# A change to a kernel

A Trainium2 kernel in raw Bass. Each change is traced through the code before it is run; then its result is given, and at the end why.

## The inputs

From the reference program:

~~~python
kernel_name = 'mk_gnn_preln_d1_gnn_r8_4055bd'
_drawn_inputs = setup_inputs
def setup_inputs(seed: int=0):
    np.random.seed(seed)
    _w = jnp.asarray
    def _rec_inputs():
        import jax
        import jax.numpy as jnp
        _gk = jax.random.key(seed)
        x = -0.000202 + 1 * jax.random.normal(jax.random.fold_in(_gk, 1), (6250, 64), jnp.float32)
        src = jax.random.randint(jax.random.fold_in(_gk, 2), (200000,), 0, 6250, jnp.int32)
        dst = jax.random.randint(jax.random.fold_in(_gk, 3), (200000,), 0, 6250, jnp.int32)
        _o = jnp.argsort(dst, stable=True)
        src = src[_o]
        dst = dst[_o]
        edge_attr_64 = jax.random.uniform(jax.random.fold_in(_gk, 12), (200000, 64), jnp.float32, 0.0, 1)
        return (x, src, dst, edge_attr_64)
    x, src, dst, edge_attr_64 = _rec_inputs()
    def _L0_gnn_setup():
        import jax, jax.numpy as jnp
        import numpy as np
        N, E, D, K = (12500, 156250, 64, 64)
        key = jax.random.key(seed)
        ks = jax.random.split(key, 12)
        s = 1.0 / np.sqrt(D)
        return {'x': jax.random.normal(ks[0], (N, D), dtype=jnp.float32), 'i': jax.random.randint(ks[1], (E,), 0, N), 'j': jax.random.randint(ks[2], (E,), 0, N), 'rbf': jax.random.uniform(ks[3], (E, K), dtype=jnp.float32), 'Wf1': jax.random.uniform(ks[4], (D, K), jnp.float32, -s, s), 'bf1': jax.random.uniform(ks[5], (D,), jnp.float32, -s, s), 'Wf2': jax.random.uniform(ks[6], (D, D), jnp.float32, -s, s), 'bf2': jax.random.uniform(ks[7], (D,), jnp.float32, -s, s), 'Wl': jax.random.uniform(ks[8], (D, D), jnp.float32, -s, s), 'bl': jax.random.uniform(ks[9], (D,), jnp.float32, -s, s), 'gamma': jnp.ones((D,), jnp.float32), 'beta': jnp.zeros((D,), jnp.float32)}
    _L0_gnn_all = _L0_gnn_setup()
    _L0_gnn_in = {k: v for k, v in _L0_gnn_all.items() if k in ('Wf1', 'bf1', 'Wf2', 'bf2', 'Wl', 'bl', 'gamma', 'beta')}
    del _L0_gnn_all
    return {'x': x, 'src': src, 'dst': dst, 'edge_attr_64': edge_attr_64, 'L0_gnn_Wf1': _L0_gnn_in['Wf1'], 'L0_gnn_bf1': _L0_gnn_in['bf1'], 'L0_gnn_Wf2': _L0_gnn_in['Wf2'], 'L0_gnn_bf2': _L0_gnn_in['bf2'], 'L0_gnn_Wl': _L0_gnn_in['Wl'], 'L0_gnn_bl': _L0_gnn_in['bl'], 'L0_gnn_gamma': _L0_gnn_in['gamma'], 'L0_gnn_beta': _L0_gnn_in['beta']}
def setup_inputs(seed=0):
    import zlib
    import numpy as np
    out = dict(_drawn_inputs(seed))
    spreads = {'L0_gnn_gamma': (1.0, 0.2), 'L0_gnn_beta': (0.0, 0.1)}
    factors = {}
    for name, (base, spread) in spreads.items():
        noise = np.random.default_rng([zlib.crc32(name.encode()), seed]).standard_normal(out[name].shape)
        drawn = base * np.exp(spread * noise) if base else spread * noise
        out[name] = jnp.asarray(drawn.astype(out[name].dtype))
    for name, factor in factors.items():
        out[name] = (out[name] * factor).astype(out[name].dtype)
    return out
~~~

## The kernel

This version passes the check below. Parts that the changes do not touch are left out, as marked.

~~~python
from contextlib import ExitStack
import concourse.bass as bass
from concourse import mybir
ALU = mybir.AluOpType
ACT = mybir.ActivationFunctionType
AX_X = mybir.AxisListType.X
F32 = mybir.dt.float32
I32 = mybir.dt.int32
I16 = mybir.dt.int16
BF16 = mybir.dt.bfloat16
U32 = mybir.dt.uint32
P = 128
D = 64
NODES = 6250
EDGES = 200000
TILES = 8
# ... lines 17 to 24 stand in the diff
EPS = 1e-5
BATCH = 8
C_IDENT, C_MASK, C_SPARE, C_PLACE = 0, P, 2 * P, 2 * P + 1
CONST_COLS = C_PLACE + 1
# ... lines 29 to 35 stand in the diff
            return ctx.enter_context(nc.sbuf_tensor(name, shape, dt))
        def psum(name, cols=512):
            return ctx.enter_context(nc.psum_tensor(name, [P, cols], F32))
        def sem(name):
            return ctx.enter_context(nc.semaphore(name))
        def pair(make):
            return [make(u) for u in range(2)]
        rows_dram = nc.dram_tensor("id_rows", (UNITS, 2 * TILES * P), I16, kind="Internal").ap()
        wxh_dram = nc.dram_tensor("wxh_rows", (ROWS, D), F32, kind="Internal").ap()
        sums_dram = [nc.dram_tensor(f"sums{j}", (ROWS, D), F32, kind="Internal").ap() for j in range(TILES)]
        x = sb("x", [P, W, D])
        h = sb("h", [P, W, D])
        work = sb("work", [P, W, D])
        square = sb("square", [P, W, D])
        zeros = sb("zeros", [P, W * D])
        stat = sb("stat", [P, 4, W])
# ... lines 52 to 65 stand in the diff
        dst_span = sb("dst_span", [BLOCKS, 3, 2])
        dst_far = sb("dst_far", [BLOCKS, 1])
        scattered = sb("scattered", [1, 1], I32)
        window_rows = sb("window_rows", [P, 2, BLOCKS])
        eps = sb("eps", [P, 1])
        silu_first = sb("silu_first", [P, 1])
        attr = pair(lambda u: sb(f"attr{u}", [P, HALF]))
        index = pair(lambda u: sb(f"index{u}", [P, 2 * TILES], I32))
        rows = pair(lambda u: sb(f"rows{u}", [P, 2 * TILES, P], I16))
        window = pair(lambda u: sb(f"window{u}", [P, D]))
        onehot = pair(lambda u: sb(f"onehot{u}", [P, TILES, P]))
        src = pair(lambda u: sb(f"src{u}", [P, TILES]))
        hidden = pair(lambda u: sb(f"hidden{u}", [P, HALF]))
        gathered = pair(lambda u: sb(f"gathered{u}", [P, TILES, D]))
        msg = pair(lambda u: sb(f"msg{u}", [P, TILES, D]))
# ... lines 81 to 89 stand in the diff
        ps_sum = psum("ps_sum")
        ps_gather = psum("ps_gather")
        ps_turn = pair(lambda s: psum(f"ps_turn{s}"))
        ps_first = psum("ps_first")
        ps_far = psum("ps_far")
        ident = const[:, C_IDENT:C_IDENT + P]
# ... lines 96 to 104 left out
        bl = value[:, V_BL:V_BL + D]
        x_loaded = pair(lambda u: sem(f"x_loaded{u}"))
        const_loaded = sem("const_loaded")
        zeros_ready = sem("zeros_ready")
        eps_ready = sem("eps_ready")
        ln_step = sem("ln_step")
        centred = sem("centred")
        squared = sem("squared")
        variance = sem("variance")
        deviation = sem("deviation")
        h_ready = sem("h_ready")
# ... lines 116 to 118 left out
        wxh_done = sem("wxh_done")
        wxh_ready = sem("wxh_ready")
        wxh_stored = sem("wxh_stored")
        ids_loaded = sem("ids_loaded")
# ... lines 123 to 134 left out
        rows_loaded = pair(lambda u: sem(f"rows_loaded{u}"))
        window_loaded = pair(lambda u: sem(f"window_loaded{u}"))
        onehot_built = pair(lambda u: sem(f"onehot_built{u}"))
        picked = pair(lambda u: sem(f"picked{u}"))
        picked_copied = pair(lambda u: sem(f"picked_copied{u}"))
        attr_loaded = pair(lambda u: sem(f"attr_loaded{u}"))
        index_loaded = pair(lambda u: sem(f"index_loaded{u}"))
        mlp1_done = pair(lambda u: sem(f"mlp1_done{u}"))
        silu_done = pair(lambda u: sem(f"silu_done{u}"))
        src_ready = pair(lambda u: sem(f"src_ready{u}"))
        match_built = pair(lambda u: sem(f"match_built{u}"))
        spare_done = sem("spare_done")
        target_ready = pair(lambda u: sem(f"target_ready{u}"))
        filter_done = pair(lambda u: sem(f"filter_done{u}"))
        gather_done = pair(lambda u: sem(f"gather_done{u}"))
        load_go = sem("load_go")
        window_go = sem("window_go")
        gather_go = sem("gather_go")
        scatter_go = sem("scatter_go")
# ... lines 154 to 160 stand in the diff
        y_done = sem("y_done")
        normal_done = sem("normal_done")
        out_ready = sem("out_ready")
        out_stored = sem("out_stored")
        def node_rows(t):
            return t.rearrange("(p w) d -> p w d", p=P)
        BATCHES = [slice(w0, min(w0 + BATCH, W)) for w0 in range(0, W, BATCH)]
        HALVES = [slice(0, 26), slice(26, W)]
        def size(part):
# ... lines 170 to 175 stand in the diff
            with eng.If(indirect == 0):
                edges(True)
            with eng.Else():
                edges(False)
# ... lines 180 to 240 stand in the diff
            steps = [0]
            def then_next(ins):
                steps[0] += 1
                ins.then_inc(pool_step, 1)
                pool.wait_ge(pool_step, steps[0])
            nc.gpsimd.memset(eps[:], EPS).then_inc(eps_ready, 1)
            nc.gpsimd.memset(ones16[:], 1.0).then_inc(b2_ready, 1)
            nc.gpsimd.memset(zeros[:], 0.0).then_inc(zeros_ready, 1)
            def b2_split():
                pool.wait_ge(b2_loaded, 32)
                rest = b2[:]
                then_next(nc.gpsimd.memset(b2_sum[:], 0.0))
                for n in range(THIRDS):
                    then_next(nc.gpsimd.tensor_copy(b2_part[:], rest))
                    if n < THIRDS - 1:
                        then_next(nc.gpsimd.tensor_tensor(b2_rest[:], rest, b2_part[:], ALU.subtract))
                        rest = b2_rest[:]
# ... lines 258 to 311 stand in the diff
                cols = part.stop - part.start
                pool.wait_ge(normal_done, n + 1)
                then_next(nc.gpsimd.tensor_tensor(work[:, part], work[:, part],
                                                  gamma.rearrange("p (o d) -> p o d", o=1)
                                                  .to_broadcast([P, cols, D]), ALU.mult))
                nc.gpsimd.tensor_tensor(work[:, part], work[:, part], x[:, part], ALU.add).then_inc(out_ready, 1)
# ... lines 318 to 330 stand in the diff
        def project(pe, n):
            cols = size(BATCHES[n])
            pe.wait_ge(hT_ready, n + 1)
            if n >= 2:
                pe.wait_ge(wxh_ready, n - 1)
            for k in range(cols // P):
# ... lines 337 to 348 stand in the diff
                pe.wait_ge(onehot_built[u], b + 1)
                for j in range(TILES):
                    last = nc.tensor.matmul(ps_gather[:, j * D:(j + 1) * D], onehot[u][:, j], window[u][:],
# ... lines 352 to 365 stand in the diff
            for j in range(TILES):
                last = nc.tensor.matmul(ps_sum[:, j * D:(j + 1) * D], last_match[u][:, j], msg[u][:, j],
                                        start=True, stop=True)
            last.then_inc(sum_done[u], 1)
        @block.tensor
        def _(pe):
            pe.wait_ge(const_loaded, 32)
            pe.wait_ge(first_ready, 1)
            for u in range(2):
                last = nc.tensor.transpose(ps_first[:, u * BLOCKS:(u + 1) * BLOCKS],
                                           dst_first[:, u:u + 1].to_broadcast([BLOCKS, P]),
                                           ident[0:BLOCKS, 0:BLOCKS])
            last.then_inc(first_spread, 1)
            pe.wait_ge(far_ready, 1)
            nc.tensor.transpose(ps_far[0:1, 0:BLOCKS], dst_far[:], ident[0:BLOCKS, 0:BLOCKS]).then_inc(far_turned, 1)
            for n, part in enumerate(BATCHES):
                pe.wait_ge(h_ready, n + 1)
                if n >= 2:
                    pe.wait_ge(hT_ready, n - 1)
                for k in range(size(part) // P):
                    last = nc.tensor.transpose(ps_turn[n % 2][:, k * P:(k + 1) * P],
                                               flat(h[:, part.start + 2 * k:part.start + 2 * k + 2, :]), ident)
                last.then_inc(h_turned, 1)
                if n >= 1:
                    project(pe, n - 1)
            project(pe, len(BATCHES) - 1)
            pe.wait_ge(b2_ready, 2)
            pe.wait_ge(wxh_ready, len(BATCHES))
# ... lines 394 to 421 stand in the diff
            act.dma_start(b2[:], b2_in).then_inc(b2_loaded, 16)
            act.dma_start(third[:], third_in).then_inc(b2_loaded, 16)
            act.dma_start(const[:], const_in).then_inc(const_loaded, 16)
            act.dma_start(value[:], value_in).then_inc(const_loaded, 16)
            act.wait_ge(ids_loaded, 16)
            nc.scalar.copy(ids16[:], ids[:]).then_inc(ids16_ready, 1)
            for n, half in enumerate(HALVES):
                act.wait_ge(centred, n + 1)
                nc.scalar.activation(square[:, half], work[:, half], ACT.Square).then_inc(squared, 1)
            act.wait_ge(variance, 1)
            act.wait_ge(eps_ready, 1)
            nc.scalar.activation(stat[:, 3], stat[:, 2], ACT.Sqrt, bias=eps[:], scale=1.0 / D).then_inc(deviation, 1)
            for n, part in enumerate(BATCHES):
                cols = size(part)
                act.wait_ge(h_turned, n + 1)
                if n >= 2:
# ... lines 438 to 472 stand in the diff
                act.dma_start(node_rows(out)[:, BATCHES[n]], work[:, BATCHES[n]]).then_inc(out_stored, 16)
            for n, part in enumerate(BATCHES):
                act.wait_ge(variance, n + 2)
                nc.scalar.activation(stat[:, 3, part], stat[:, 2, part], ACT.Sqrt, bias=eps[:],
                                     scale=1.0 / D).then_inc(deviation, 1)
                if n >= 2:
                    store(n - 2)
            store(len(BATCHES) - 2)
            store(len(BATCHES) - 1)
            act.wait_ge(out_stored, 16 * len(BATCHES))
        @block.vector
        def _(dve):
            steps = [0]
            def then_next(ins):
                steps[0] += 1
                ins.then_inc(ln_step, 1)
                dve.wait_ge(ln_step, steps[0])
            def wide(column, n):
                return column.rearrange("p (w o) -> p w o", o=1).to_broadcast([P, n, D])
            def centre(part, y):
                then_next(nc.vector.tensor_reduce(stat[:, 0, part], y, AX_X, ALU.add))
# ... lines 494 to 504 stand in the diff
            then_next(nc.vector.scalar_tensor_tensor(out=high, in0=high, scalar=1.0 - P, in1=first,
# ... lines 506 to 518 stand in the diff
                                    place, None, ALU.add).then_inc(window_rows_ready, 1)
            dve.wait_ge(far_turned, 1)
# ... lines 521 to 551 stand in the diff
                for j in range(TILES):
                    last = nc.vector.scalar_tensor_tensor(
                        out=last_match[u][:, j], in0=rows[u][:, j, :],
# ... lines 555 to 561 stand in the diff
                    dve.wait_ge(picked_copied[u], b + 1)
                else:
                    dve.wait_ge(gather_done[u], 16 * TILES * (b + 1))
# ... lines 565 to 605 stand in the diff
                nc.vector.tensor_reduce(stat[:, 2, part], square[:, part], AX_X, ALU.add).then_inc(variance, 1)
                dve.wait_ge(deviation, n + 2)
                then_next(nc.vector.reciprocal(stat[:, 0, part], stat[:, 3, part]))
                nc.vector.tensor_tensor(work[:, part], work[:, part], wide(stat[:, 0, part], cols), ALU.mult
                                        ).then_inc(normal_done, 1)
def kernel(**inputs):
    import numpy as np
    import concourse.bacc as bacc
    from concourse.bass_utils import run_bass_kernel_spmd
    def get(name):
        return np.asarray(inputs[name])
    f32 = np.float32
    x = np.zeros((ROWS, D), f32)
    x[:NODES] = get("x")
    attr = np.zeros((UNITS * UNIT, D), f32)
    attr[:EDGES] = get("edge_attr_64")
    attr = np.ascontiguousarray(attr.reshape(UNITS, 2, HALF, D).transpose(0, 1, 3, 2)).reshape(UNITS, P, HALF)
    def by_tile(ids, fill):
        padded = fill.astype(np.int32)
        padded[:EDGES] = ids
        return padded.reshape(UNITS, 2, CHUNKS, P).transpose(0, 3, 2, 1).reshape(UNITS, P, TILES)
    places = np.arange(UNITS * UNIT)
    index = np.ascontiguousarray(np.concatenate(
        [by_tile(get("src"), NODES + places % P), by_tile(get("dst"), np.full_like(places, NODES - 1))], axis=2))
    rows = np.ascontiguousarray(index.transpose(0, 2, 1)).reshape(BLOCKS, 2, 2 * TILES, P)
    const = np.zeros((P, CONST_COLS), f32)
    const[:, C_PLACE] = np.arange(P)
    third = np.eye(THIRDS, dtype=f32)
    const[:, C_IDENT:C_IDENT + P] = np.eye(P)
    const[:, C_MASK:C_MASK + P] = np.triu(np.ones((P, P)))
    const[:, C_SPARE] = NODES + np.arange(P)
    value = np.zeros((P, VALUE_COLS), f32)
    for at, name in ((V_W1, "L0_gnn_Wf1"), (V_W2, "L0_gnn_Wf2"), (V_WL, "L0_gnn_Wl")):
        value[:D, at:at + D] = get(name).T
        value[D:, at + D:at + P] = get(name).T
    value[:, V_GAMMA:V_GAMMA + D] = get("L0_gnn_gamma")
    value[:, V_BETA:V_BETA + D] = get("L0_gnn_beta")
# ... lines 643 to 649 stand in the diff
    args = [nc.dram_tensor(name, a.shape, mybir.dt.from_np(a.dtype), kind="ExternalInput").ap()
            for name, a in arrays.items()]
    out = nc.dram_tensor("out_rows", (ROWS, D), F32, kind="ExternalOutput").ap()
    build(nc, *args, out)
    result = run_bass_kernel_spmd(nc, [arrays], core_ids=[0])
    return result.results[0]["out_rows"][:NODES]
~~~

## The check

Each version is built for the chip and then run in the instruction-level simulator with its race detector on. The run must end, and the outputs must be finite and agree with the reference within bounds. A version can fail by a data race, a semaphore race, a deadlock, NaN or inf, wrong values, a read of memory that it has not written, or a refusal by the build. The simulator fills memory that was never written with NaN and refuses most reads of bytes that still belong to an earlier tile.

## Change 1, to the kernel above

~~~diff
--- before.py
+++ after.py
@@ -17,8 +17,11 @@
 UNIT = TILES * P
 HALF = UNIT // 2
 CHUNKS = TILES // 2
-UNITS = 2 * (-(-EDGES // (2 * UNIT)))
+QUAD = 4
+UNITS = QUAD * (-(-EDGES // (QUAD * UNIT)))
+QUADS = UNITS // QUAD
 BLOCKS = UNITS // 2
+FEW = TILES // 2
 W = -(-(NODES + P) // P)
 W += W % 2
 ROWS = W * P
@@ -29,7 +32,12 @@
 V_W1, V_W2, V_WL, V_GAMMA, V_BETA, V_BL, V_B1 = 0, P, 2 * P, 3 * P, 3 * P + D, 3 * P + 2 * D, 3 * P + 3 * D
 VALUE_COLS = V_B1 + 1
 THIRDS = 3
-B2_COLS = TILES * D
+def scatters(g):
+    held = [j for j in range(TILES) if g * UNIT + (j % 2) * HALF + (j // 2) * P < EDGES]
+    few = g < QUAD or g >= UNITS - QUAD
+    return [(j, j % FEW if few else j) for j in held]
+def landings(a, g):
+    return 16 * sum(to == a for before in range(g) for _, to in scatters(before))
 def build(nc, x_in, attr_in, index_in, rows_in, third_in, const_in, value_in, b2_in, out):
     with ExitStack() as ctx:
         def sb(name, shape, dt=F32):
@@ -52,14 +60,14 @@
         hT = pair(lambda u: sb(f"hT{u}", [P, 512]))
         const = sb("const", [P, CONST_COLS])
         value = sb("value", [P, VALUE_COLS])
-        b2 = sb("b2", [THIRDS, B2_COLS])
+        b2 = sb("b2", [THIRDS, D])
         third = sb("third", [THIRDS, THIRDS])
         ones16 = sb("ones16", [THIRDS, P], BF16)
-        b2_part = sb("b2_part", [THIRDS, TILES * D], BF16)
-        b2_rest = sb("b2_rest", [THIRDS, TILES * D])
-        b2_sum = sb("b2_sum", [THIRDS, TILES * D])
-        b2_row = sb("b2_row", [THIRDS, TILES * D])
-        b2_thirds = sb("b2_thirds", [THIRDS, TILES * D], BF16)
+        b2_part = sb("b2_part", [THIRDS, D], BF16)
+        b2_rest = sb("b2_rest", [THIRDS, D])
+        b2_sum = sb("b2_sum", [THIRDS, D])
+        b2_row = sb("b2_row", [THIRDS, D])
+        b2_thirds = sb("b2_thirds", [THIRDS, D], BF16)
         ids = sb("ids", [BLOCKS, 2, 2 * TILES, P], I32)
         ids16 = sb("ids16", [BLOCKS, 2, 2 * TILES, P], I16)
         dst_first = sb("dst_first", [BLOCKS, 2])
@@ -81,9 +89,10 @@
         last_match = pair(lambda u: sb(f"last_match{u}", [P, TILES, P]))
         matches = pair(lambda u: sb(f"matches{u}", [P, TILES]))
         spare = pair(lambda u: sb(f"spare{u}", [P, TILES]))
-        target = pair(lambda u: sb(f"target{u}", [P, TILES], U32))
-        summed = pair(lambda u: sb(f"summed{u}", [P, TILES, D]))
-        parts = pair(lambda u: sb(f"parts{u}", [P, TILES, BATCH, D]))
+        target = [sb(f"target{q}", [P, TILES], U32) for q in range(QUAD)]
+        summed = [sb(f"summed{q}", [P, TILES, D]) for q in range(QUAD)]
+        parts = pair(lambda u: sb(f"parts{u}", [P, FEW, BATCH, D]))
+        more = [square[:], zeros[:].rearrange("p (w d) -> p w d", d=D)] + [sb(f"more{k}", [P, W, D])[:] for k in range(2)]
         side = pair(lambda u: sb(f"side{u}", [P, BATCH, D]))
         ps_hidden = psum("ps_hidden")
         ps_filter = psum("ps_filter")
@@ -154,7 +163,11 @@
         msg_done = sem("msg_done")
         sum_done = pair(lambda u: sem(f"sum_done{u}"))
         sum_copied = sem("sum_copied")
-        settled = [sem(f"settled{j}") for j in range(TILES)]
+        earlier_landed = sem("earlier_landed")
+        cleared = [sem(f"cleared{a}") for a in range(TILES)]
+        settled = [sem(f"settled{a}") for a in range(TILES)]
+        more_loaded = [sem(f"more_loaded{k}") for k in range(TILES - FEW)]
+        more_added = sem("more_added")
         parts_loaded = pair(lambda u: sem(f"parts_loaded{u}"))
         whole_done = sem("whole_done")
         side_done = sem("side_done")
@@ -170,6 +183,21 @@
             return (part.stop - part.start) * D
         def flat(t):
             return t.rearrange("p w d -> p (w d)")
+        def run_units(eng, step):
+            for t in range(QUAD):
+                step(t, 0)
+            with eng.Fori(0, QUADS - 2) as r:
+                for t in range(QUAD, 2 * QUAD):
+                    step(t, r)
+            for t in range(UNITS - QUAD, UNITS):
+                step(t, 0)
+        def uses(t, r):
+            return 2 * r + t // 2
+        def later_quad(t, r):
+            return t >= QUAD or not isinstance(r, int)
+        def clear(eng, a):
+            eng.dma_start(node_rows(sums_dram[a]), zeros[:].rearrange("p (w d) -> p w d", d=D)
+                          ).then_inc(cleared[a], 16)
         def choose(eng, edges):
             eng.wait_ge(way_ready, 1)
             indirect = eng.value_load(scattered[0:1, 0:1], min_val=0, max_val=1)
@@ -180,61 +208,77 @@
         block = ctx.enter_context(nc.Block())
         @block.sync
         def _(sp):
-            sp.dma_start(ids[:], rows_in).then_inc(ids_loaded, 16)
             for u in range(2):
                 sp.dma_start(x[:, HALVES[u]], node_rows(x_in)[:, HALVES[u]]).then_inc(x_loaded[u], 16)
-            def load(g, u):
+            sp.dma_start(ids[:], rows_in).then_inc(ids_loaded, 16)
+            def load(t, r=0):
+                u, g = t % 2, QUAD * r + t
                 sp.dma_start(index[u][:], index_in[g]).then_inc(index_loaded[u], 16)
                 sp.dma_start(attr[u][:], attr_in[g]).then_inc(attr_loaded[u], 16)
-            def load_rows(g, u):
+            def load_rows(t, r=0):
+                u, g = t % 2, QUAD * r + t
                 sp.dma_start(rows[u][:].rearrange("p j e -> p (j e)"),
                              rows_dram[bass.ds(g, 1)].to_broadcast([P, 2 * TILES * P])).then_inc(rows_loaded[u], 16)
-            def buffers_free(u, n, windowed):
+            def buffers_free(t, r, windowed):
+                u, n = t % 2, uses(t, r)
                 if not windowed:
                     sp.wait_ge(gather_done[u], 16 * TILES * n)
                 sp.wait_ge(src_ready[u], n)
                 sp.wait_ge(match_built[u], n)
                 sp.wait_ge(mlp1_done[u], n)
                 sp.sem_inc(load_go, 1)
-            def load_window(u, n):
+            def load_window(t, r=0):
+                u, n = t % 2, uses(t, r)
                 sp.wait_ge(index_loaded[u], 16 * (n + 1))
                 sp.wait_ge(picked[u], n)
                 sp.sem_inc(window_go, 1)
                 first = sp.value_load(index[u][0:1, TILES:TILES + 1], min_val=0, max_val=NODES - 1)
                 sp.dma_start(window[u][:], wxh_dram[bass.ds(first, P), :]).then_inc(window_loaded[u], 16)
-            load(0, 0)
-            load(1, 1)
+            load(0)
+            load(1)
+            sp.wait_ge(zeros_ready, 1)
+            clear(sp, 0)
             sp.wait_ge(ids16_ready, 1)
             sp.dma_start(rows_dram.rearrange("(b u) e -> b (u e)", u=2),
                          ids16[:].rearrange("b u j e -> b (u j e)")).then_inc(rows_stored, 16)
             sp.wait_ge(rows_stored, 16)
-            load_rows(0, 0)
-            load_rows(1, 1)
+            load_rows(0)
+            load_rows(1)
             for n, part in enumerate(BATCHES):
                 sp.wait_ge(wxh_ready, n + 1)
                 sp.dma_start(node_rows(wxh_dram)[:, part], square[:, part]).then_inc(wxh_stored, 16)
             sp.wait_ge(wxh_stored, 16 * len(BATCHES))
             def edges(windowed):
                 if windowed:
-                    load_window(0, 0)
-                    load_window(1, 0)
-                with sp.Fori(0, BLOCKS - 1) as b:
-                    for u in range(2):
-                        buffers_free(u, b + 1, windowed)
-                        load(2 * b + 2 + u, u)
-                        load_rows(2 * b + 2 + u, u)
-                        if windowed:
-                            load_window(u, b + 1)
+                    load_window(0)
+                    load_window(1)
+                for a in range(1, FEW):
+                    clear(sp, a)
+                def step(t, r):
+                    buffers_free(t, r, windowed)
+                    load(t, r)
+                    load_rows(t, r)
+                    if windowed:
+                        load_window(t, r)
+                for t in range(2, QUAD):
+                    step(t, 0)
+                for a in range(FEW, TILES):
+                    clear(sp, a)
+                with sp.Fori(0, QUADS - 1) as r:
+                    for t in range(QUAD, 2 * QUAD):
+                        step(t, r)
             choose(sp, edges)
-            for j in range(TILES):
-                sp.wait_ge(settled[j], 16 * (UNITS + 1))
+            for k, a in enumerate(range(FEW, TILES)):
+                sp.wait_ge(settled[a], landings(a, UNITS))
+                sp.dma_start(more[k], node_rows(sums_dram[a])).then_inc(more_loaded[k], 16)
+            for a in range(FEW):
+                sp.wait_ge(settled[a], landings(a, UNITS))
             for n, part in enumerate(BATCHES):
                 if n >= 2:
                     sp.wait_ge(whole_done, n - 1)
                     sp.wait_ge(side_done, n - 1)
-                    sp.wait_ge(y_done, n - 1)
-                for j in range(TILES):
-                    sp.dma_start(parts[n % 2][:, j, 0:part.stop - part.start], node_rows(sums_dram[j])[:, part]
+                for a in range(FEW):
+                    sp.dma_start(parts[n % 2][:, a, 0:part.stop - part.start], node_rows(sums_dram[a])[:, part]
                                  ).then_inc(parts_loaded[n % 2], 16)
         @block.gpsimd
         def _(pool):
@@ -258,54 +302,49 @@
                     then_next(nc.gpsimd.tensor_scalar(b2_row[:], b2_part[:], third[:, n:n + 1], None, ALU.mult))
                     then_next(nc.gpsimd.tensor_tensor(b2_sum[:], b2_sum[:], b2_row[:], ALU.add))
                 nc.gpsimd.tensor_copy(b2_thirds[:], b2_sum[:]).then_inc(b2_ready, 1)
-            def clear(accumulators):
-                for j in accumulators:
-                    pool.dma_start(node_rows(sums_dram[j]), zeros[:].rearrange("p (w d) -> p w d", d=D)
-                                   ).then_inc(settled[j], 16)
-            pool.wait_ge(zeros_ready, 1)
-            clear(range(TILES // 2))
             b2_split()
             pool.wait_ge(centred, len(HALVES))
             pool.wait_ge(const_loaded, 32)
             nc.gpsimd.tensor_tensor(x[:], x[:], beta.rearrange("p (o d) -> p o d", o=1).to_broadcast([P, W, D]),
                                     ALU.add).then_inc(x_beta_done, 1)
-            def gather(u, n):
-                pool.wait_ge(index_loaded[u], 16 * n)
-                pool.wait_ge(sum_done[u], n - 1)
+            def gather(t, r):
+                u, n = t % 2, uses(t, r)
+                pool.wait_ge(index_loaded[u], 16 * (n + 1))
+                pool.wait_ge(sum_done[u], n)
                 pool.sem_inc(gather_go, 1)
                 for j in range(TILES):
                     pool.indirect_dma_start(
                         gathered[u][:, j], None, wxh_dram,
                         bass.IndirectOffsetOnAxis(ap=index[u][:, TILES + j:TILES + j + 1].bitcast(U32), axis=0),
                     ).then_inc(gather_done[u], 16)
-            def scatter(u, n, g):
-                pool.wait_ge(target_ready[u], n)
-                pool.wait_ge(sum_copied, g + 1)
-                for j in range(TILES):
-                    pool.wait_ge(settled[j], 16 * (g + 1))
-                    pool.sem_inc(scatter_go, 1)
+            def scatter(t, r):
+                u, slot = t % 2, t % QUAD
+                pool.wait_ge(target_ready[u], uses(t, r) + 1)
+                pool.wait_ge(sum_copied, QUAD * r + t + 1)
+                tiles = scatters(t)
+                taken = [0] * TILES
+                for k, (j, a) in enumerate(tiles):
+                    if t < QUAD:
+                        pool.wait_ge(cleared[a], 16)
+                    pool.wait_ge(settled[a], 16 * QUAD * r + landings(a, t) + 16 * taken[a])
+                    taken[a] += 1
+                    pool.sem_inc(scatter_go if k < len(tiles) - 1 else earlier_landed, 1)
                     pool.indirect_dma_start(
-                        sums_dram[j], bass.IndirectOffsetOnAxis(ap=target[u][:, j:j + 1], axis=0),
-                        summed[u][:, j], None, compute_op=ALU.add).then_inc(settled[j], 16)
+                        sums_dram[a], bass.IndirectOffsetOnAxis(ap=target[slot][:, j:j + 1], axis=0),
+                        summed[slot][:, j], None, compute_op=ALU.add).then_inc(settled[a], 16)
             pool.wait_ge(wxh_stored, 16 * len(BATCHES))
             def edges(windowed):
-                if windowed:
-                    for u in range(2):
-                        pool.wait_ge(window_loaded[u], 16)
-                else:
-                    gather(0, 1)
-                clear(range(TILES // 2, TILES))
-                with pool.Fori(0, BLOCKS - 1) as b:
+                def step(t, r):
+                    if t == QUAD - 1:
+                        for a in range(FEW, TILES):
+                            pool.wait_ge(cleared[a], 16)
                     if not windowed:
-                        gather(1, b + 1)
-                    scatter(0, b + 1, 2 * b)
-                    if not windowed:
-                        gather(0, b + 2)
-                    scatter(1, b + 1, 2 * b + 1)
-                if not windowed:
-                    gather(1, BLOCKS)
-                scatter(0, BLOCKS, UNITS - 2)
-                scatter(1, BLOCKS, UNITS - 1)
+                        if t == 0:
+                            gather(0, 0)
+                        if t + 1 < UNITS:
+                            gather(t + 1, r)
+                    scatter(t, r)
+                run_units(pool, step)
             choose(pool, edges)
             def finish(n):
                 part = BATCHES[n]
@@ -318,13 +357,11 @@
             pool.wait_ge(x_beta_done, 1)
             for n, part in enumerate(BATCHES):
                 cols = part.stop - part.start
-                pool.wait_ge(parts_loaded[n % 2], 16 * TILES * (n // 2 + 1))
+                pool.wait_ge(parts_loaded[n % 2], 16 * FEW * (n // 2 + 1))
                 if n >= 2:
                     pool.wait_ge(y_done, n - 1)
-                then_next(nc.gpsimd.tensor_tensor(side[n % 2][:, 0:cols], parts[n % 2][:, 4, 0:cols],
-                                                  parts[n % 2][:, 5, 0:cols], ALU.add))
-                nc.gpsimd.tensor_tensor(side[n % 2][:, 0:cols], side[n % 2][:, 0:cols],
-                                        parts[n % 2][:, 6, 0:cols], ALU.add).then_inc(side_done, 1)
+                nc.gpsimd.tensor_tensor(side[n % 2][:, 0:cols], parts[n % 2][:, 2, 0:cols],
+                                        parts[n % 2][:, 3, 0:cols], ALU.add).then_inc(side_done, 1)
                 if n >= 1:
                     finish(n - 1)
             finish(len(BATCHES) - 1)
@@ -337,12 +374,13 @@
                 last = nc.tensor.matmul([ps_hidden, ps_filter][n % 2][:, k * P:(k + 1) * P],
                                         hT[n % 2][:, k * P:(k + 1) * P], wl, start=True, stop=True)
             last.then_inc(wxh_done, 1)
-        def enter_unit(pe, u, b):
+        def enter_unit(pe, t, r=0):
+            u, b = t % 2, uses(t, r)
             pe.wait_ge(attr_loaded[u], 16 * (b + 1))
             pe.wait_ge(silu_done[1 - u], b + u)
             nc.tensor.matmul(ps_hidden[:], w1, attr[u][:], start=True, stop=True).then_inc(mlp1_done[u], 1)
-        def middle_of_unit(pe, u, b, windowed):
-            g = 2 * b + u
+        def middle_of_unit(pe, t, r, windowed):
+            u, b, g = t % 2, uses(t, r), QUAD * r + t
             if windowed:
                 pe.wait_ge(picked_copied[1 - u], b + u)
                 pe.wait_ge(window_loaded[u], 16 * (b + 1))
@@ -352,14 +390,16 @@
                                             start=True, stop=True)
                 last.then_inc(picked[u], 1)
             pe.wait_ge(msg_done, g)
-            nc.tensor.matmul(ps_filter[:], ones16[:], b2_thirds[:], start=True, stop=False)
+            nc.tensor.matmul(ps_filter[:].rearrange("p (j d) -> p j d", d=D), ones16[:],
+                             b2_thirds[:].rearrange("k (o d) -> k o d", o=1).to_broadcast([THIRDS, TILES, D]),
+                             start=True, stop=False)
             pe.wait_ge(silu_done[u], b + 1)
             for k in range(CHUNKS):
                 last = nc.tensor.matmul(ps_filter[:, k * P:(k + 1) * P], hidden[u][:, k * P:(k + 1) * P], w2,
                                         start=False, stop=(k == CHUNKS - 1))
             last.then_inc(filter_done[u], 1)
-        def leave_unit(pe, u, b):
-            g = 2 * b + u
+        def leave_unit(pe, t, r=0):
+            u, b, g = t % 2, uses(t, r), QUAD * r + t
             pe.wait_ge(sum_copied, g)
             pe.wait_ge(msg_done, g + 1)
             pe.wait_ge(match_built[u], b + 1)
@@ -394,28 +434,30 @@
             pe.wait_ge(window_rows_ready, 1)
             pe.wait_ge(way_ready, 1)
             def edges(windowed):
-                enter_unit(pe, 0, 0)
-                middle_of_unit(pe, 0, 0, windowed)
-                enter_unit(pe, 1, 0)
-                with pe.Fori(0, BLOCKS - 1) as b:
-                    for u in range(2):
-                        middle_of_unit(pe, 1 - u, b + u, windowed)
-                        leave_unit(pe, u, b)
-                        enter_unit(pe, u, b + 1)
-                middle_of_unit(pe, 1, BLOCKS - 1, windowed)
-                leave_unit(pe, 0, BLOCKS - 1)
-                leave_unit(pe, 1, BLOCKS - 1)
+                def step(t, r):
+                    if t == 0:
+                        enter_unit(pe, 0)
+                    if t == 1:
+                        leave_unit(pe, 0)
+                    middle_of_unit(pe, t, r, windowed)
+                    if t >= 2:
+                        leave_unit(pe, t - 1, r)
+                    if t + 1 < UNITS:
+                        enter_unit(pe, t + 1, r)
+                run_units(pe, step)
+                leave_unit(pe, UNITS - 1)
             choose(pe, edges)
+            pe.wait_ge(more_added, 1)
             for n, part in enumerate(BATCHES):
                 cols = size(part)
-                pe.wait_ge(parts_loaded[n % 2], 16 * TILES * (n // 2 + 1))
+                pe.wait_ge(parts_loaded[n % 2], 16 * FEW * (n // 2 + 1))
                 if n >= 2:
                     pe.wait_ge(y_done, n - 1)
                 total = [ps_hidden, ps_filter][n % 2][:, 0:cols]
                 nc.tensor.matmul(total, ident, flat(h[:, part]), start=True, stop=False)
-                for j in range(4):
-                    last = nc.tensor.matmul(total, ident, flat(parts[n % 2][:, j, 0:cols // D]),
-                                            start=False, stop=(j == 3))
+                for a in range(2):
+                    last = nc.tensor.matmul(total, ident, flat(parts[n % 2][:, a, 0:cols // D]),
+                                            start=False, stop=(a == 1))
                 last.then_inc(whole_done, 1)
         @block.scalar
         def _(act):
@@ -438,35 +480,37 @@
                     act.wait_ge(wxh_done, n - 1)
                 nc.scalar.copy(hT[n % 2][:, :cols], ps_turn[n % 2][:, :cols]).then_inc(hT_ready, 1)
             nc.scalar.activation(silu_first[:], eps[:], ACT.Silu).then_inc(silu_table, 1)
-            def silu(u, b):
+            def silu(t, r=0):
+                u, b = t % 2, uses(t, r)
                 act.wait_ge(mlp1_done[u], b + 1)
                 act.wait_ge(filter_done[u], b)
                 nc.scalar.activation(hidden[u][:], ps_hidden[:], ACT.Silu, bias=b1).then_inc(silu_done[u], 1)
-            def copy_picked(u, b):
+            def copy_picked(t, r):
+                u, b = t % 2, uses(t, r)
                 act.wait_ge(picked[u], b + 1)
                 act.wait_ge(sum_done[u], b)
                 nc.scalar.copy(gathered[u][:].rearrange("p j d -> p (j d)"), ps_gather[:]
                                ).then_inc(picked_copied[u], 1)
-            def copy_sum(u, b):
+            def copy_sum(t, r=0):
+                u, b, g = t % 2, uses(t, r), QUAD * r + t
                 act.wait_ge(sum_done[u], b + 1)
-                for j in range(TILES):
-                    act.wait_ge(settled[j], 16 * (2 * b + u))
-                nc.scalar.copy(summed[u][:].rearrange("p j d -> p (j d)"), ps_sum[:]).then_inc(sum_copied, 1)
+                if later_quad(t, r):
+                    act.wait_ge(earlier_landed, g - QUAD + 2)
+                nc.scalar.copy(summed[t % QUAD][:].rearrange("p j d -> p (j d)"), ps_sum[:]).then_inc(sum_copied, 1)
             def edges(windowed):
-                silu(0, 0)
-                if windowed:
-                    copy_picked(0, 0)
-                silu(1, 0)
-                with act.Fori(0, BLOCKS - 1) as b:
-                    for u in range(2):
-                        if windowed:
-                            copy_picked(1 - u, b + u)
-                        copy_sum(u, b)
-                        silu(u, b + 1)
-                if windowed:
-                    copy_picked(1, BLOCKS - 1)
-                copy_sum(0, BLOCKS - 1)
-                copy_sum(1, BLOCKS - 1)
+                def step(t, r):
+                    if t == 0:
+                        silu(0)
+                    if t == 1:
+                        copy_sum(0)
+                    if windowed:
+                        copy_picked(t, r)
+                    if t >= 2:
+                        copy_sum(t - 1, r)
+                    if t + 1 < UNITS:
+                        silu(t + 1, r)
+                run_units(act, step)
+                copy_sum(UNITS - 1)
             choose(act, edges)
             def store(n):
                 act.wait_ge(out_ready, n + 1)
@@ -494,11 +538,24 @@
                 then_next(nc.vector.tensor_scalar(stat[:, 1, part], stat[:, 0, part], -1.0 / D, None, ALU.mult))
                 return nc.vector.tensor_tensor(work[:, part], y, wide(stat[:, 1, part], part.stop - part.start),
                                                ALU.add)
+            for n, half in enumerate(HALVES):
+                dve.wait_ge(x_loaded[n], 16)
+                centre(half, x[:, half]).then_inc(centred, 1)
             first, low, high, most = dst_first[:], dst_span[:, 0, :], dst_span[:, 1, :], dst_span[:, 2, :]
+            dst = ids[:, :, TILES:2 * TILES, :].rearrange("b u j e -> b u (j e)")
             dve.wait_ge(ids_loaded, 16)
-            dst = ids[:, :, TILES:2 * TILES, :].rearrange("b u j e -> b u (j e)")
             nc.vector.tensor_copy(first, dst[:, :, 0]).then_inc(first_ready, 1)
+            for n, half in enumerate(HALVES):
+                dve.wait_ge(squared, n + 1)
+                last = nc.vector.tensor_reduce(stat[:, 2, half], square[:, half], AX_X, ALU.add)
+            last.then_inc(variance, 1)
             nc.vector.tensor_reduce(low, dst, AX_X, ALU.min)
+            dve.wait_ge(deviation, 1)
+            then_next(nc.vector.reciprocal(stat[:, 0], stat[:, 3]))
+            for part in BATCHES:
+                nc.vector.scalar_tensor_tensor(out=h[:, part], in0=work[:, part], scalar=0.0,
+                                               in1=wide(stat[:, 0, part], part.stop - part.start),
+                                               op0=ALU.max, op1=ALU.mult).then_inc(h_ready, 1)
             then_next(nc.vector.tensor_reduce(high, dst, AX_X, ALU.max))
             dve.wait_ge(first_ready, 1)
             then_next(nc.vector.tensor_tensor(low, first, low, ALU.subtract))
@@ -506,13 +563,13 @@
                                                      op0=ALU.add, op1=ALU.subtract))
             then_next(nc.vector.tensor_tensor(most, low, high, ALU.max))
             nc.vector.tensor_reduce(dst_far[:], most, AX_X, ALU.max).then_inc(far_ready, 1)
-            for n, half in enumerate(HALVES):
-                dve.wait_ge(x_loaded[n], 16)
-                centre(half, x[:, half]).then_inc(centred, 1)
-            for n, half in enumerate(HALVES):
-                dve.wait_ge(squared, n + 1)
-                last = nc.vector.tensor_reduce(stat[:, 2, half], square[:, half], AX_X, ALU.add)
-            last.then_inc(variance, 1)
+            for n, part in enumerate(BATCHES):
+                dve.wait_ge(wxh_done, n + 1)
+                nc.vector.tensor_tensor(square[:, part], [ps_hidden, ps_filter][n % 2][:, 0:size(part)]
+                                        .rearrange("p (w d) -> p w d", d=D),
+                                        bl.rearrange("p (o d) -> p o d", o=1)
+                                        .to_broadcast([P, part.stop - part.start, D]), ALU.add
+                                        ).then_inc(wxh_ready, 1)
             dve.wait_ge(const_loaded, 32)
             dve.wait_ge(first_spread, 1)
             nc.vector.tensor_scalar(window_rows[:].rearrange("p u b -> p (u b)"), ps_first[:, 0:2 * BLOCKS],
@@ -521,31 +578,21 @@
             then_next(nc.vector.tensor_reduce(dst_first[0:1, 0:1], ps_far[0:1, 0:BLOCKS], AX_X, ALU.max))
             nc.vector.tensor_scalar(scattered[:], dst_first[0:1, 0:1], 0.0, None, ALU.is_gt
                                     ).then_inc(way_ready, 1)
-            dve.wait_ge(deviation, 1)
-            then_next(nc.vector.reciprocal(stat[:, 0], stat[:, 3]))
-            for part in BATCHES:
-                nc.vector.scalar_tensor_tensor(out=h[:, part], in0=work[:, part], scalar=0.0,
-                                               in1=wide(stat[:, 0, part], part.stop - part.start),
-                                               op0=ALU.max, op1=ALU.mult).then_inc(h_ready, 1)
-            for n, part in enumerate(BATCHES):
-                dve.wait_ge(wxh_done, n + 1)
-                nc.vector.tensor_tensor(square[:, part], [ps_hidden, ps_filter][n % 2][:, 0:size(part)]
-                                        .rearrange("p (w d) -> p w d", d=D),
-                                        bl.rearrange("p (o d) -> p o d", o=1)
-                                        .to_broadcast([P, part.stop - part.start, D]), ALU.add
-                                        ).then_inc(wxh_ready, 1)
-            def src_columns(u, b):
+            def src_columns(t, r):
+                u, b = t % 2, uses(t, r)
                 dve.wait_ge(index_loaded[u], 16 * (b + 1))
                 dve.wait_ge(target_ready[u], b)
                 nc.vector.tensor_copy(src[u][:], index[u][:, 0:TILES]).then_inc(src_ready[u], 1)
-            def onehots(u, b):
+            def onehots(t, r):
+                u, b = t % 2, uses(t, r)
                 dve.wait_ge(picked[u], b)
                 dve.wait_ge(rows_loaded[u], 16 * (b + 1))
                 nc.vector.tensor_scalar(onehot[u][:].rearrange("p j e -> p (j e)"),
                                         rows[u][:, TILES:2 * TILES, :].rearrange("p j e -> p (j e)"),
                                         window_rows[:, u, bass.ds(b, 1)], None, ALU.is_equal
                                         ).then_inc(onehot_built[u], 1)
-            def last_matches(u, b):
+            def last_matches(t, r):
+                u, b = t % 2, uses(t, r)
                 dve.wait_ge(rows_loaded[u], 16 * (b + 1))
                 dve.wait_ge(src_ready[u], b + 1)
                 dve.wait_ge(sum_done[u], b)
@@ -555,7 +602,13 @@
                         scalar=src[u][:, j:j + 1], in1=mask, op0=ALU.is_equal, op1=ALU.mult,
                         accum_out=matches[u][:, j:j + 1])
                 last.then_inc(match_built[u], 1)
-            def messages(u, b, windowed):
+            def prepare(t, r, windowed):
+                src_columns(t, r)
+                if windowed:
+                    onehots(t, r)
+                last_matches(t, r)
+            def messages(t, r, windowed):
+                u, b = t % 2, uses(t, r)
                 dve.wait_ge(filter_done[u], b + 1)
                 dve.wait_ge(sum_done[u], b)
                 if windowed:
@@ -565,41 +618,42 @@
                 nc.vector.tensor_tensor(msg[u][:].rearrange("p j d -> p (j d)"), ps_filter[:],
                                         gathered[u][:].rearrange("p j d -> p (j d)"), ALU.mult
                                         ).then_inc(msg_done, 1)
-            def targets(u, b):
-                g = 2 * b + u
+            def targets(t, r=0):
+                u, b, g = t % 2, uses(t, r), QUAD * r + t
                 dve.wait_ge(match_built[u], b + 1)
                 nc.vector.tensor_scalar(spare[u][:], matches[u][:], 1.0, spare_row, ALU.is_gt,
                                         ALU.mult).then_inc(spare_done, 1)
                 dve.wait_ge(spare_done, g + 1)
-                for j in range(TILES):
-                    dve.wait_ge(settled[j], 16 * g)
-                nc.vector.tensor_tensor(target[u][:], spare[u][:], src[u][:], ALU.max
+                if later_quad(t, r):
+                    dve.wait_ge(earlier_landed, g - QUAD + 2)
+                nc.vector.tensor_tensor(target[t % QUAD][:], spare[u][:], src[u][:], ALU.max
                                         ).then_inc(target_ready[u], 1)
-            def prepare(u, b, windowed):
-                src_columns(u, b)
-                if windowed:
-                    onehots(u, b)
-                last_matches(u, b)
             def edges(windowed):
-                prepare(0, 0, windowed)
-                messages(0, 0, windowed)
-                prepare(1, 0, windowed)
-                with dve.Fori(0, BLOCKS - 1) as b:
-                    for u in range(2):
-                        messages(1 - u, b + u, windowed)
-                        targets(u, b)
-                        prepare(u, b + 1, windowed)
-                messages(1, BLOCKS - 1, windowed)
-                targets(0, BLOCKS - 1)
-                targets(1, BLOCKS - 1)
+                def step(t, r):
+                    if t == 0:
+                        prepare(0, 0, windowed)
+                    messages(t, r, windowed)
+                    if t == 0:
+                        targets(0)
+                    if t >= 2:
+                        targets(t - 1, r)
+                    if t + 1 < UNITS:
+                        prepare(t + 1, r, windowed)
+                run_units(dve, step)
+                targets(UNITS - 1)
             choose(dve, edges)
+            for k in range(TILES - FEW):
+                dve.wait_ge(more_loaded[k], 16)
+                total = nc.vector.tensor_tensor(h[:], h[:], more[k], ALU.add)
+                if k < TILES - FEW - 1:
+                    then_next(total)
+            total.then_inc(more_added, 1)
             for n, part in enumerate(BATCHES):
                 cols = part.stop - part.start
                 dve.wait_ge(whole_done, n + 1)
-                then_next(nc.vector.tensor_tensor(flat(h[:, part]), [ps_hidden, ps_filter][n % 2][:, 0:size(part)],
-                                                  flat(parts[n % 2][:, TILES - 1, 0:cols]), ALU.add))
                 dve.wait_ge(side_done, n + 1)
-                nc.vector.tensor_tensor(h[:, part], h[:, part], side[n % 2][:, 0:cols], ALU.add).then_inc(y_done, 1)
+                nc.vector.tensor_tensor(flat(h[:, part]), [ps_hidden, ps_filter][n % 2][:, 0:size(part)],
+                                        flat(side[n % 2][:, 0:cols]), ALU.add).then_inc(y_done, 1)
                 dve.wait_ge(y_done, n + 1)
                 then_next(centre(part, h[:, part]))
                 then_next(nc.vector.tensor_tensor(square[:, part], work[:, part], work[:, part], ALU.mult))
@@ -643,7 +697,7 @@
     value[:D, V_B1] = get("L0_gnn_bf1")
     value[D:, V_B1] = get("L0_gnn_bf1")
     value[:, V_BL:V_BL + D] = get("L0_gnn_bl")
-    b2 = np.ascontiguousarray(np.tile(get("L0_gnn_bf2"), (THIRDS, TILES)))
+    b2 = np.ascontiguousarray(np.tile(get("L0_gnn_bf2"), (THIRDS, 1)))
     nc = bacc.Bacc("TRN2", target_bir_lowering=False, num_devices=1)
     arrays = {"x_in": x, "attr_in": attr, "index_in": index, "rows_in": rows,
               "third_in": third, "const_in": const, "value_in": value, "b2_in": b2}
~~~

### Trace

1. Hunks in order.
   - Constants: UNITS = 4·ceil(200000/4096) = 196 as before (2·98), QUADS = 49, BLOCKS = 98, FEW = 4. `scatters` and `landings` are new.
   - `b2*` shrink to [3, 64]. `target` and `summed` go from 2 to 4 slots, `parts` to 4 accumulators, and `more` is new (`square`, `zeros`, two fresh buffers).
   - Semaphores `earlier_landed`, `cleared`, `more_loaded`, `more_added` are added. `run_units`, `uses`, `clear` are new.
   - SP: clears move here, loads go by quad, and the tail loads `more`.
   - GpSimd: new scatter mapping and waits, shorter `side`.
   - PE: broadcast b2 matmul, units by step, two `parts` matmuls.
   - ScalarE and VectorE: units by step, `earlier_landed` replaces the `settled` waits, the prologue is reordered, `h` takes the `more` sums.
   - Host: `b2` is tiled (3, 1).

2. Space. W = 50, so a [P, W, D] buffer is 12800 bytes. Growth is 25600 (`more`) + 4096 (`summed`) + 64 (`target`); savings are 16384 (`parts`) and 8960 (`b2*`). Net is about +4.4 KB, and the visible buffers sum to about 195 KB, under the roughly 208 KiB usable. No refusal there.

3. b2 matmul. The moving operand is [3, 8, 64] with a step of 0 in the middle dim and the output is [P, 8, 64], 512 fp32, one bank. Partitions stay in dim 0. The host array is (3, 64), the same shape as `b2`. Column j·64+d still receives b2[d].

4. VectorE prologue. `far_ready` now follows `h_ready`; PE waits `far_ready` before its `h_ready` loop. Can they deadlock? VectorE raises `far_ready` before its first `wait_ge(wxh_done, n + 1)`, and `deviation` needs nothing from PE. No cycle. `bl` is read before VectorE's own `const_loaded` wait, but `wxh_done` comes from PE after `pe.wait_ge(const_loaded, 32)`, so the load is ordered.

5. PE and VectorE trips. t=0: enter 0, middle 0, enter 1. t=1: leave 0 (needs msg_done ≥ 1), middle 1, enter 2. t=2: middle 2, leave 1, enter 3. VectorE: prepare 0, messages 0, targets 0, prepare 1; messages 1, prepare 2 (needs sum_done[0] ≥ 1, given by leave 0); messages 2, targets 1, prepare 3 (needs sum_done[1] ≥ 1, given by leave 1). ScalarE's copy_sum 0, silu 2, copy_sum 1, silu 3 fit. No deadlock.

6. Clears. Pool's t=0 scatter waits cleared[0..3], which SP issues before `step(2, 0)`. At t=3 it waits cleared[4..7]; SP issues those after `step(3, 0)`, whose waits on the other engines are for unit 1 only. This ends. A single 16 per semaphore is exact.

7. Scatter counts. First quad: each of a=0..3 gets two landings per unit, 8 in all; a=4..7 get none. At r=0, t=4: the wait on settled[0] is 128 and on settled[4] is 0. At r=46, t=7: 16·184 is added, right for unit 191. Trailing t=192 uses `landings(a, 192)`, exact. Unit 195 starts at edge 199680; held tiles are j = 0, 2, 4, mapped to a = 0, 2, 0. Each accumulate waits for the previous one on its accumulator, so no add is lost.

8. Slot reuse. Old `copy_sum` waited on every `settled[j]`; now it is `act.wait_ge(earlier_landed, g - QUAD + 2)`. The marker comes once per unit, before that unit's last scatter, so value n means unit n-1 has passed all its waits. g=4 waits for 2: unit 1 has waited settled[0..3] for all of unit 0. Sound. g=7 waits for 5: unit 4 waits on all of unit 3's targets. Middle, g=100: unit 97 waits all eight accumulators, covering unit 96. Sound.

9. Does it hold across the switch back to few accumulators? g=193 waits for 191 (unit 190, eight waits) and g=194 for 192 (unit 191, eight waits), both sound. g=195 waits for 193, the marker of unit 192. Unit 192 has `few` true, so it waits only on settled[0..3]. Unit 191 (t=7, r=46) scattered `summed[3][:, 4..7]` with `target[3][:, 4..7]` to a=4..7. Nothing on GpSimd waits for those four landings afterwards.

10. Is another order present? settled[4..7] at the full count is waited only by SP, after its edge loop. ScalarE's `copy_sum(195)` writes all of `summed[3]` (195 % 4 = 3), and VectorE's `targets(195)` writes `target[3]`. Their remaining waits (`sum_done`, `match_built`, `spare_done`) derive from loads and matmuls, not those DMAs. The Trainium skill's DMA page says DMAs through one engine are not ordered for writes, though a later completed descriptor implies an earlier one on that queue and engine has finished reading. Unit 192's tile 0 has landed before its tile 4 is issued, so on the chip these reads are probably over; whether the race detector credits this is not shown. By semaphores alone, unit 191's reads of slot 3 and the overwrite for unit 195 are unordered.

11. `more` loads. `square`: SP already waited `wxh_stored`. `zeros`: the load waits settled[5], whose scatters follow Pool's waits on every `cleared`, so the clears have finished reading. All eight accumulators are read only at full counts.

12. Finish. `h` gains a=4..7 before `more_added`; PE adds a=0,1 and `side` brings 2,3. Each is counted once. `parts` reload waits `whole_done` and `side_done`, its only readers; `side` waits `y_done`. Values are right.

13. Weighing. Arithmetic, counts and deadlock checks close. The one open place is the last unit: slot 3 is rewritten under a marker that covers only a=0..3 while unit 191 used a=4..7. Timing leaves three units between them, so values would stay right; a detector working from semaphores should report a data race on `summed3` or `target3`. A detector that credits queue read order would let it pass. The forecast is a data race.

Verdict before the run: it fails with a data race (chance of passing: 40 in 100).

### Result

The version passed the check.

## Why change 1 passed

A near version failed with a data race:

~~~text
RaceCondition: Single-core race (core 0)
WRITE(target3) without proper synchronization with prior op READ(target3) that updates settled0 to 128, but this WRITE only waited on settled0 >= 112.
Prior Instruction I-753 :  PL DMACopy out=[dt.float32@sums0_set:[[64, 6400], [1, 64]]] in=[dt.float32@summed3_set+256:[[512, 128], [1, 64]], dt.uint32@target3_set+4:[[8, 128], [1, 1]], R[Pool_last_index_751]] queue=qPoolDynamic mode=Copy oob_is_err=True cce_op=AluOpType.add single_packet=False ant_dge_precooked=False  update:S[settled0]+=16
[cut]
~~~

From that version to this one:

~~~diff
--- before.py
+++ after.py
@@ -194,4 +194,6 @@
         def uses(t, r):
             return 2 * r + t // 2
+        def later_quad(t, r):
+            return t >= QUAD or not isinstance(r, int)
         def clear(eng, a):
             eng.dma_start(node_rows(sums_dram[a]), zeros[:].rearrange("p (w d) -> p w d", d=D)
@@ -493,5 +495,5 @@
                 u, b, g = t % 2, uses(t, r), QUAD * r + t
                 act.wait_ge(sum_done[u], b + 1)
-                if t >= QUAD:
+                if later_quad(t, r):
                     act.wait_ge(earlier_landed, g - QUAD + 2)
                 nc.scalar.copy(summed[t % QUAD][:].rearrange("p j d -> p (j d)"), ps_sum[:]).then_inc(sum_copied, 1)
@@ -623,5 +625,5 @@
                                         ALU.mult).then_inc(spare_done, 1)
                 dve.wait_ge(spare_done, g + 1)
-                if t >= QUAD:
+                if later_quad(t, r):
                     dve.wait_ge(earlier_landed, g - QUAD + 2)
                 nc.vector.tensor_tensor(target[t % QUAD][:], spare[u][:], src[u][:], ALU.max
~~~

Slots `summed[t % QUAD]` and `target[t % QUAD]` must not be rewritten while unit g-4's scatter DMAs read them. `earlier_landed, g - QUAD + 2` is the guard: it shows that unit g-3 has passed waits that, in the looped quads, cover all of unit g-4's landings.

The weak place is the lagged call. At t=4 the loop runs `copy_sum(t - 1, r)` and `targets(t - 1, r)` with t=3, although for r≥1 the unit is g=4r+3. `not isinstance(r, int)` keeps the wait there. At r=0 it asks only for 1, which unit 0 supplies.

The near version tested `t >= QUAD`, so this call skipped the wait. Its message fits g=7: I-753 reads `target3_set+4`, unit 3's tile j=4, and brings settled0 to 128. Unit 6's wait for 4 covers only unit 3's own waits, where settled0 reached 112. Those are the message's two numbers. A `summed3` race was likely too, but is not named.

At the end, unit 195 waits for unit 192's marker, which follows the landing of unit 192's tile 0 at all 16 increments. The DMA page says an earlier descriptor on that queue and engine has then finished reading, so unit 191's reads of slot 3 are over. That the checker credits this is likely.

On a chip. No chip run of this version is shown, and a pass in the simulator leaves that open.

The trace in hindsight. The forecast was wrong. Step 13 rested on "a detector working from semaphores should report a data race". The near version's message does count semaphore waits, but no printed line establishes a detector that ignores queue read order. Step 10 had already stated the rule that closes the case: a later completed descriptor implies that an earlier one on that queue and engine has finished reading. Reuse of a `summed` slot, the data source, needs only the reads to be over, not the accumulates to have landed. Step 9's statement that nothing on GpSimd waits for the four landings is correct, but it does not make the overwrite unsafe. The passing version therefore shows no second fault there; unit 191's reads precede unit 192's landed tile 0 on the one software DMA queue.

Step 8 missed the sharpest place. It checked g=7 without tracing its call, `targets(t - 1, r)` at t=4 with r=1, which passes t=3. Reading `later_quad` against that argument would have shown why the test on r exists. The arithmetic of steps 2 and 7 recounts correctly.

To carry over. When a software-pipelined loop calls a stage with `t - 1`, evaluate each first-use guard at the first step of a later trip. For reuse of a DMA's source buffer, ask whether a later completed DMA on the same queue and engines already shows that the reads are over.
